# A change to a kernel

A Trainium2 kernel in raw Bass. Each change is traced through the code before it is run; then its result is given, and at the end why.

## The inputs

From the reference program:

~~~python
kernel_name = 'mk_recurrent_d1_jaxref_r8_d7aa6b'
~~~

The reference program's inputs, by name, type and shape:

~~~text
L0_attn_x: float32 [16, 512, 128]
L0_attn_conv_w: float32 [128, 1, 4]
L0_attn_conv_b: float32 [128]
L0_attn_W_r: float32 [128, 128]
L0_attn_b_r: float32 [128]
L0_attn_W_i: float32 [128, 128]
L0_attn_b_i: float32 [128]
L0_attn_log_a: float32 [128]
L0_attn_W_out: float32 [128, 128]
L0_attn_gamma: float32 [128]
L0_ffn_wqkv: float32 [2, 128, 1536]
L0_ffn_q_scale: float32 [2, 64]
L0_ffn_k_scale: float32 [2, 64]
L0_ffn_wo: float32 [2, 512, 128]
L0_ffn_ln_g: float32 [2, 128]
L0_ffn_ln_b: float32 [2, 128]
L0_ffn_w1: float32 [2, 128, 682]
L0_ffn_b1: float32 [2, 682]
L0_ffn_w2: float32 [2, 341, 128]
L0_ffn_b2: float32 [2, 128]
~~~

## The kernel

This version passes the check below. Parts that the changes do not touch are left out, as marked.

~~~python
from contextlib import ExitStack
import numpy as np
import concourse.bass as bass
from concourse import mybir
F32 = mybir.dt.float32
BF16 = mybir.dt.bfloat16
F32R = mybir.dt.float32r
ALU = mybir.AluOpType
ACT = mybir.ActivationFunctionType
AX = mybir.AxisListType.X
NB, L, D = 16, 512, 128
TPB = L // 128
NT = NB * TPB
DEPTH, HEADS, DH, WIN = 2, 8, 64, 64
# ... lines 15 to 20 left out
THREE = ((1, 0), (0, 1), (0, 0))
ATTN = "natural_log_exp_and_others"
MIXED = "gelu_and_others"
def program(nc, d, out):
    ctx = ExitStack()
    with ctx:
        def sb(name, shape, dt=F32):
            return ctx.enter_context(nc.sbuf_tensor(name, shape, dt))
        def sem(name):
            return ctx.enter_context(nc.semaphore(name))
        X = sb("X", [128, NB * L])
        A = sb("A", [128, NB * L])
        B = sb("B", [128, NB * L])
        wqkv = sb("wqkv", [128, 2, 3 * INNER], F32R)
        wo = sb("wo", [128, DEPTH, 4, 128])
        w1r = sb("w1r", [128, 2, 2 * HID], F32R)
        w2r = sb("w2r", [128, 2, 3, 128], F32R)
# ... lines 38 to 57 left out
        oT = sb("oT", [128, 4, L])
        norm = sb("norm", [128, 3 * L])
        slots = norm.rearrange("p (k n) -> p k n", k=3)
        h2, sq = [norm[:, 0:L], norm[:, 2 * L:3 * L]], norm[:, L:2 * L]
        msq, rt = norm[:, L:L + 128], norm[:, L + 128:L + 256]
        hsh = sb("hsh", [128, 2, L])
        side = sb("side", [128, 3, L])
        hT = sb("hT", [128, 2, 2, L], F32R)
        ps = ctx.enter_context(nc.psum_tensor("ps", [128, 8, 512], F32))
# ... lines 67 to 74 left out
        with ExitStack() as phase:
            room = sp_("room", [128, L])
            sp_("kept", [128, 2048 - L])
            hnr = sp_("hnr", [128, 2, 2, L], F32R)
            hxf = sp_("hxf", [128, 3, L])
            hxr = sp_("hxr", [128, 2, 2, 3, L], F32R)
        CB, BR, BI, LA = (cols[:, i:i + 1] for i in range(4))
        cw = [cols[:, 4 + j:5 + j] for j in range(4)]
        one, eps_ln, eps_rms, ln2x8, mln2, part = (cst[:, i:i + 1] for i in range(6))
        avg = part.to_broadcast([128, 32])
        ax, ez, u, dd, lnu, ru, half, nx, mx = (ab[:, i:i + 1] for i in range(9))
        hbr, hbi, whole = ab[:, 9:10], ab[:, 10:11], ab[:, 13:14]
        gpart = [ab[:, 11:12], ab[:, 12:13]]
        tq = [t1, t3]
        xr = [side[:, 0, :], side[:, 1, :]]
        xnb = side[:, 2, :]
        wk = [side[:, 0, :], side[:, 1, :]]
        wraw = B[:, 0:3 * INNER]
# ... lines 93 to 103 stand in the diff
        xd = d["x"].rearrange("b (t p) d -> b p t d", p=128)
        od = out.rearrange("b (t p) d -> b p t d", p=128)
        rows = nc.dram_tensor("rows", (DEPTH * NB, L), F32, kind="Internal").ap()
        def lcol(l, j):
            return cols[:, 8 + 9 * l + j:9 + 9 * l + j]
        def seq(buf, b):
            return buf[:, b * L:(b + 1) * L]
        def tiles(buf):
            return buf.rearrange("p (t d) -> p t d", t=TPB)
        def heads(buf):
            return buf.rearrange("p (h e) -> p h e", e=DH)
        def hit(i, first):
            b, r = divmod(i - first, 4)
            return b if r == 0 and 0 <= b < NB else None
        def due(i, first, ramp):
            b = hit(i, first)
            return [c for c in ramp if ramp[c] == i] + ([b] if b is not None and b not in ramp else [])
        STATS, ROOT, NORM, TURN, SHIFT = {1: -1, 2: 3}, {1: -1, 2: 4}, {1: -1, 2: 5}, {1: 0, 2: 6}, {1: 2, 2: 7}
        def gated(m, j):
            return gl[2] if m == 2 * NB - 1 and j == 2 else hxf[:, j, :]
# ... lines 124 to 127 left out
        def end_bank(b):
            return 7 if b < NB - 3 else 3 + b - (NB - 3)
        def moments(m, bank):
            first, second = ps[:, bank, 256:384], ps[:, bank, 384:512]
            return (first, second) if m % 2 == 0 else (second, first)
        def windows(t, w):
            k = (2 * t + w) % 5
            return slice(k, k + 2) if k < 4 else slice(0, 5, 4)
        def masks(t, w):
            if t == 0 and w == 0:
                return slice(0, 2)
            return slice(2, 4) if (2 * t + w) % 5 < 4 else slice(1, 3)
        def den(s):
# ... lines 141 to 149 stand in the diff
        s_out = [sem("s_out0"), sem("s_out1")]
        s_qkv, s_vm, s_sim, s_tpq, s_tpk, s_tpp, s_av = (
            sem(n_) for n_ in ("s_qkv", "s_vm", "s_sim", "s_tpq", "s_tpk", "s_tpp", "s_av"))
        s_wo, s_mom, s_tx, s_mmo, s_ug, s_ua, s_y, s_gr, s_gi, s_te, s_b1, s_wm = (
            sem(n_) for n_ in ("s_wo", "s_mom", "s_tx", "s_mmo", "s_ug", "s_ua", "s_y", "s_gr", "s_gi", "s_te", "s_b1", "s_wm"))
        s_sq, s_rr0, s_rr, s_PT, s_v, s_qk, s_o, s_e = (
            sem(n_) for n_ in ("s_sq", "s_rr0", "s_rr", "s_PT", "s_v", "s_qk", "s_o", "s_e"))
        s_x, s_sqh, s_m2, s_rv, s_rs, s_ln0, s_ln, s_ez, s_lnu, s_whi, s_hnhi, s_gl, s_r, s_ti, s_w2hi, s_hxhi, s_cv0, s_h0hi = (
            sem(n_) for n_ in ("s_x", "s_sqh", "s_m2", "s_rv", "s_rs", "s_ln0", "s_ln", "s_ez", "s_lnu", "s_whi",
                               "s_hnhi", "s_gl", "s_r", "s_ti", "s_w2hi", "s_hxhi", "s_cv0", "s_h0hi"))
        s_dec, s_rt0, s_rt, s_osq, s_rms0, s_rms, s_s, s_th = (
            sem(n_) for n_ in ("s_dec", "s_rt0", "s_rt", "s_osq", "s_rms0", "s_rms", "s_s", "s_th"))
        s_cst, s_tabm, s_t2, s_ss0, s_ss, s_nm, s_rd, s_kt, s_wlo, s_w2lo, s_h0, s_hxlo1 = (
            sem(n_) for n_ in ("s_cst", "s_tabm", "s_t2", "s_ss0", "s_ss", "s_nm", "s_rd", "s_kt", "s_wlo", "s_w2lo", "s_h0", "s_hxlo1"))
        s_bn, s_st, s_dcy, s_dk, s_xadd, s_vmax, s_var, s_b1g, s_gp, s_wc, s_gh, s_oa = (
            sem(n_) for n_ in ("s_bn", "s_st", "s_dcy", "s_dk", "s_xadd", "s_vmax", "s_var", "s_b1g", "s_gp", "s_wc", "s_gh", "s_oa"))
        s_hn = [sem("s_hn0"), sem("s_hn1")]
        s_hxf, s_xf, s_cv, s_xi, s_a2n, s_hs, s_osum, s_eg, s_em, s_eo = (
            sem(n_) for n_ in ("s_hxf", "s_xf", "s_cv", "s_xi", "s_a2n", "s_hs", "s_osum", "s_eg", "s_em", "s_eo"))
        s_zero, s_nmr, s_nrm, s_add, s_tn, s_pn, s_hi, s_h, s_hnlo, s_a2, s_in, s_hxlo, s_wlo1, s_tabm1, s_pm, s_po = (
            sem(n_) for n_ in ("s_zero", "s_nmr", "s_nrm", "s_add", "s_tn", "s_pn", "s_hi", "s_h", "s_hnlo", "s_a2", "s_in", "s_hxlo", "s_wlo1", "s_tabm1", "s_pm", "s_po"))
        def tensor(e):
            def mm(o, lhsT, rhs, start=True, stop=True):
                return e.matmul(o, lhsT, rhs, start=start, stop=stop, skip_group_check=True)
            def ln_turn(b, bank):
                e.wait_ge(s_nrm, b + 1)
                for t in range(TPB):
                    k = e.transpose(ps[:, bank, t * 128:(t + 1) * 128], xnb[:, t * 128:(t + 1) * 128], idf[:])
                k.then_inc(s_tx, 1)
            def product(o, b, t, n):
                for j, (p, q) in enumerate(THREE):
                    k = mm(o, hT[:, b % 2, p, t * 128:(t + 1) * 128], wqkv[:, q, n * 512:(n + 1) * 512], j == 0, j == 2)
                return k
            def qk_proj(l, i):
# ... lines 184 to 187 left out
                elif i == 0:
                    e.wait_ge(s_wlo1, 2)
# ... lines 190 to 197 left out
            def v_proj(l, i):
# ... lines 199 to 202 left out
                elif i == 0:
                    e.wait_ge(s_wlo1, 3)
# ... lines 205 to 230 left out
            def sims(l, i):
# ... lines 232 to 234 left out
                if n == 0:
                    e.wait_ge(s_mask, 48)
                if n:
                    e.wait_ge(s_rd, 2 * n)
                for hh, (p, _) in enumerate(HALF):
                    for w in range(2):
                        mm(ps[64 * w:64 * w + 64, 3 + hh, :].rearrange("p (c k) -> p c k", c=4), idb[p, p],
                           mask[p, masks(t, w), :].rearrange("p s k -> p (s k)").unsqueeze(1).to_broadcast([64, 4, 128]), True, False)
                for c in range(4):
                    for hh, (p, _) in enumerate(HALF):
                        for w in range(2):
                            k = mm(ps[64 * w:64 * w + 64, 3 + hh, c * 128:(c + 1) * 128].rearrange("p (s k) -> p s k", s=2),
# ... lines 247 to 249 left out
            def attend(l, i):
# ... lines 251 to 263 left out
                for c in range(4):
                    for w in range(2):
                        for hh in range(2):
                            V = Vn if w else Vs
                            h = 2 * c + hh
                            k = mm(ps[64 * hh:64 * hh + 64, 7, c * 128 + w * 64:c * 128 + w * 64 + 64],
                                   V[:, t, h * DH:(h + 1) * DH], PT[:, 4 * hh + c, 64 * w:64 * w + 64])
                k.then_inc(s_av, 1)
            def proj(l, i):
# ... lines 273 to 276 left out
                if i == 0:
                    e.wait_ge(s_wc, 2 * l + 2)
                    if l == 0:
                        e.wait_ge(s_wts, 32)
# ... lines 281 to 291 left out
                for c in range(4):
                    k = mm(ps[:, 2, t % 2 * 128:t % 2 * 128 + 128], wo[:, l, c, :], oT[:, c, t * 128:(t + 1) * 128], c == 0, c == 3)
                k.then_inc(s_wo, 1)
            def sums(l, b, bank):
                m = l * NB + b
                e.wait_ge(s_h2, 32 * (m + 1))
                e.wait_ge(s_sqh, m + 1)
                for j in range(4):
                    k = mm(ps[32 * j:32 * j + 32, bank, 256:512].rearrange("p (k n) -> p k n", k=2), avg,
                           slots[:, m % 2:m % 2 + 2, j * 128:(j + 1) * 128])
                k.then_inc(s_mom, 1)
            def w1_mean(l, h):
# ... lines 304 to 307 left out
                mm(ps[:, 2, 136:136 + HID], gpart[l].to_broadcast([128, 128]), w1h[h]).then_inc(s_wm, 1)
            def bias1(l):
                e.wait_ge(s_w1, 16 * (l + 1))
# ... lines 311 to 314 left out
                for h in range(2):
                    for j, (o, n) in enumerate(CH):
                        k = mm(ps[0:n, 2, 3 * h + j:3 * h + j + 1], w1[:, h * HID + o:h * HID + o + n], lcol(l, 1))
                k.then_inc(s_b1, 1)
            def rec_out(b):
                bank = rec_bank(b)
                e.wait_ge(s_hs, b + 1)
                a = seq(A, b)
                for t in range(TPB):
                    k = mm(ps[:, bank, t * 128:(t + 1) * 128], a[:, t * 128:(t + 1) * 128], wr[:, 2, :])
                k.then_inc(s_mmo, 2)
            def rec_out_half(b, u):
# ... lines 327 to 330 left out
                for t in range(2):
                    k = mm(ps[:, 2, 256 + t * 128:384 + t * 128], a[:, u * 256 + t * 128:u * 256 + (t + 1) * 128], wr[:, 2, :])
                k.then_inc(s_mmo, 1)
            def three(l, b, bank, o, n):
                for c, (p, q) in enumerate(THREE):
                    k = mm(ps[0:n, bank, :], w1r[:, q, o:o + n], hnr[:, b % 2, p, :], c == 0, c == 2)
# ... lines 337 to 357 left out
            def up(l, b):
                e.wait_ge(s_hnlo, l * NB + b + 1)
                for j in range(3):
                    up_gate(l, b, j)
                    up_in(l, b, j)
            def down(l, b):
                m = l * NB + b
                bank = down_bank(m)
                if b == 0:
                    e.wait_ge(s_w2lo, l + 1)
                if m == 2 * NB - 1:
                    e.wait_ge(s_hxf, 3 * m + 1)
                elif m == NB - 1:
# ... lines 371 to 376 stand in the diff
                    mm(ps[:, bank, :], w2r[0:n, 0, j, :], hxr[0:n, b % 2, 0, j, :], False, False)
                for j, (o, n) in enumerate(CH):
                    if m < 2 * NB - 1:
                        e.wait_ge(s_hxlo, 3 * m + j + 1)
                    else:
                        e.wait_ge(s_hxlo1, j + 1)
                    k = mm(ps[:, bank, :], w2r[0:n, 0, j, :], hxr[0:n, b % 2, 1, j, :], False, j == 2)
                k.then_inc(s_y, 1)
            def gates(b):
                e.wait_ge(s_cv, 3 * (b + 1))
                if b == 0:
                    e.wait_ge(s_o, NT)
                elif b == 2:
# ... lines 390 to 392 left out
                mm(ps[:, 7, :], wr[:, 0, :], cv[b % 2]).then_inc(s_gr, 1)
            def gates2(b):
                e.wait_ge(s_r, b + 1)
                mm(ps[:, 7, :], wr[:, 1, :], cv[b % 2]).then_inc(s_gi, 1)
# ... lines 397 to 408 left out
            def spin(n):
                for _ in range(n):
                    mm(ps[:, 4, :], zero[:, 0:128], zero)
# ... lines 412 to 414 left out
            e.wait_ge(s_idf, 16)
# ... lines 416 to 418 left out
            for l in range(DEPTH):
# ... lines 420 to 512 left out
        def scalar(e):
# ... lines 514 to 528 left out
            def ln_keep(b, bank):
# ... lines 530 to 532 left out
                act(seq(X, b), ps[:, bank, :], ACT.Copy).then_inc(s_x, 1)
# ... lines 534 to 564 left out
            def rec_scale(b):
                e.wait_ge(s_rms, 1)
                e.wait_ge(s_oa, 2 * b + 2)
                for t in range(TPB):
                    a = A[:, b * L + t * 128:b * L + (t + 1) * 128]
                    k = act(a, a, ACT.Copy, scale=ro[:, b, t:t + 1])
                k.then_inc(s_s, 1)
            def square_mean(l, b, bank):
                m = l * NB + b
                e.wait_ge(s_mom, m + 1)
                act(msq, moments(m, bank)[0], ACT.Square).then_inc(s_m2, 1)
# ... lines 576 to 583 left out
            def square_h(l, b):
                m = l * NB + b
                e.wait_ge(s_h2, 32 * (m + 1))
                if b == 0:
                    e.wait_ge(s_wlo, 4 + l)
                if m:
                    e.wait_ge(s_row, 16 * m)
# ... lines 591 to 605 left out
            def keep_p(l, i):
# ... lines 607 to 610 left out
                act(PT[:], ps[:, 5:7, :].rearrange("p s (g q) -> p (s g) q", g=4), ACT.Copy).then_inc(s_PT, 1)
# ... lines 612 to 620 left out
            def keep_v(l, i):
# ... lines 622 to 630 left out
                act(Vn[:, t, :], ps[:, 7, :], ACT.Copy).then_inc(s_v, 1)
            def keep_q(l, i):
# ... lines 633 to 636 left out
                act(qT[:], ps[:, 5, :].rearrange("p (c q) -> p c q", c=4), ACT.Copy).then_inc(s_qk, 1)
            def keep_o(l, i):
# ... lines 639 to 646 left out
                act(oT[:, :, t * 128:(t + 1) * 128], ps[:, 7, :].rearrange("p (c q) -> p c q", c=4),
                    ACT.Copy).then_inc(s_o, 1)
            def split_hn(l, b):
                m = l * NB + b
                e.wait_ge(s_hn[l], b + 1)
                if b > 1:
                    e.wait_ge(s_ua, 3 * (m - 1))
                act(hnr[:, b % 2, 0, :], seq(B, b), ACT.Copy).then_inc(s_hnhi, 1)
# ... lines 655 to 662 left out
            def split_hx(l, b, j):
                m, n = l * NB + b, CH[j][1]
                e.wait_ge(s_hxf, 3 * m + j + 1)
                if b == 0:
                    e.wait_ge(s_av, (l + 1) * NT)
                elif b > 1:
                    e.wait_ge(s_y, m - 1)
                act(hxr[0:n, b % 2, 0, j, :], gated(m, j)[0:n, :], ACT.Copy).then_inc(s_hxhi, 1)
# ... lines 671 to 696 left out
            def round_wqkv1(c):
                act(wqkv[:, 0, c * 512:(c + 1) * 512], wraw1[c], ACT.Copy).then_inc(s_whi, 1)
            def first_shift():
                act(hT[64:128, 0, :, 0:1], hsh[64:128, :, 0:1], ACT.Copy).then_inc(s_h0hi, 1)
                e.wait_ge(s_tx, 1)
                act(hT[0:64, 0, 0, :], ps[0:64, 2, :], ACT.Copy).then_inc(s_h0hi, 1)
                act(hT[64:128, 0, 0, 1:L], ps[64:128, 2, 0:L - 1], ACT.Copy).then_inc(s_h0hi, 1)
# ... lines 704 to 706 left out
            for c in range(3):
# ... lines 708 to 710 left out
                act(wqkv[:, 0, c * 512:(c + 1) * 512], wraw[:, c * 512:(c + 1) * 512], ACT.Copy).then_inc(s_whi, 1)
# ... lines 712 to 715 left out
            for l in range(DEPTH):
                if l:
                    e.preload_act_table_set(ATTN)
                for i in range(NT + 4):
# ... lines 720 to 759 left out
                        for b in due(i, 1, {0: 2}):
                            rec_decay(b)
                        for b in due(i, 2, {0: 4}):
                            rec_root1(b)
                        for b in due(i, 3, {0: 5}):
                            rec_root2(b)
                        if (b := hit(i, 9)) is not None:
                            square_h(l, b)
                        if NT < i < NT + 3:
                            rec_square(i - NT + NB - 3)
                    if i == 1:
                        keep_q(l, 0)
                        norm_rt(l, 1)
                    if i == 6:
                        e.wait_ge(s_wc, 2 * l + 2)
                        act(w1r[:, 0, :], w1, ACT.Copy).then_inc(s_whi, 1)
                    if i == (3 if l else 7):
# ... lines 777 to 783 stand in the diff
                    if i == NT + 2:
                        e.wait_ge(s_ss0, (l + 1) * NT)
                        split_hn(l, 1)
                    if l == 0 and i == NT:
                        e.wait_ge(s_qkv, NT)
                        e.wait_ge(s_wq1, 32)
                        round_wqkv1(0)
                        round_wqkv1(1)
                    if 0 <= i - 3 < NT:
                        keep_p(l, i - 3)
                    if 0 <= i - 2 < NT:
                        exps(l, i - 2, 0)
                    if l == 0 and i == NT + 1:
                        e.wait_ge(s_tx, NB)
                        conv(0)
                    if l == 0 and i == NT + 1:
                        e.wait_ge(s_dcy, 1)
                        act(ez, ax, ACT.Exp, scale=-1.0).then_inc(s_ez, 1)
                    if l == 0 and i == NT + 2:
                        e.wait_ge(s_dcy, 2)
                        act(lnu, u, ACT.Ln).then_inc(s_lnu, 1)
# ... lines 805 to 818 stand in the diff
                    if b == 1:
                        square_h(l, NB - 1)
                    if b < NB:
                        gelu(l, b, 2)
                    if b == NB - 1:
                        split_hx(l, b, 0)
                        if l:
                            split_hx(l, b, 1)
                            split_hx(l, b, 2)
                    if l == 0 and b == 3:
                        e.wait_ge(s_wq2, 16)
                        round_wqkv1(2)
                    if l == 0 and b < NB:
                        gates(b)
                        if b + 1 < NB:
                            conv(b + 1)
                        if b == NB - 1:
                            split_hx(l, b, 1)
# ... lines 837 to 845 stand in the diff
                        e.preload_act_table_set(ATTN)
                        log_var(l, NB - 1)
                        root_var(l, NB - 1)
                        e.preload_act_table_set(MIXED)
                    if l and 0 <= b - 2 < NB:
                        end_turn(b - 2)
                    if l and b == NB - 1:
                        rec_scale(b)
        def vector(e):
            def ts(o, a, s1, s2, op0, op1):
                return e.tensor_scalar(o, a, s1, s2, op0, op1)
            def ts1(o, a, s1, op0):
                return e.tensor_scalar(o, a, s1, None, op0)
            def set_decay(part):
                if part == 0:
                    e.wait_ge(s_mask, 48)
# ... lines 862 to 865 left out
                if part == 1:
# ... lines 867 to 872 left out
                    e.tensor_tensor(dd, ez, dd, ALU.subtract).then_inc(s_dk, 1)
# ... lines 874 to 896 left out
            def first_norm():
                e.wait_ge(s_ln, 1)
                for t in range(TPB):
                    k = ts(xnb[:, t * 128:(t + 1) * 128], tiles(xr[0])[:, t, :], mv[:, 0, t, 0:1], rst[:, t:t + 1],
                           ALU.subtract, ALU.mult)
                k.then_inc(s_nrm, 1)
            def first_rest():
                e.wait_ge(s_h0hi, 2)
                e.tensor_tensor(hT[0:64, 0, 1, :], ps[0:64, 2, :], hT[0:64, 0, 0, :].bitcast(F32), ALU.subtract).then_inc(s_h0, 1)
                e.wait_ge(s_h0hi, 3)
                e.tensor_tensor(hT[64:128, 0, 1, 1:L], ps[64:128, 2, 0:L - 1], hT[64:128, 0, 0, 1:L].bitcast(F32),
                                ALU.subtract).then_inc(s_h0, 1)
            def split_wqkv(c, x):
                n = slice(c * 512, (c + 1) * 512)
                e.wait_ge(s_whi, c + 1)
                e.tensor_tensor(wqkv[:, 1, n], x, wqkv[:, 0, n].bitcast(F32), ALU.subtract).then_inc(s_wlo, 1)
            def set_table(t):
                qv = qs0.rearrange("p (i s e) -> p i s e", i=2, s=2)
                if t == 0:
                    e.wait_ge(s_tab0, 16)
                    e.wait_ge(s_qks, 16)
                else:
                    e.wait_ge(s_tab, 16)
# ... lines 920 to 975 left out
            def proj_add(l, b, u, bank):
                m = l * NB + b
                x = X[:, b * L + u * 256:b * L + u * 256 + 256]
                e.wait_ge(s_wo, 4 * m + 2 * u + 2)
                if l == 0:
                    e.wait_ge(s_xa, 16 * (b + 1))
                e.tensor_tensor(x, ps[:, bank, 0:256], x, ALU.add).then_inc(s_xadd, 1)
            def variance(l, b, bank):
                m = l * NB + b
                both = moments(m, bank)[1]
# ... lines 986 to 988 left out
                e.tensor_tensor(rt, both, msq, ALU.subtract).then_inc(s_var, 1)
            def scale_h(b):
                m = NB + b
                e.wait_ge(s_rb, 16 * (m + 1))
                e.tensor_tensor(seq(B, b), h2[m % 2], seq(B, b), ALU.mult).then_inc(s_hn[1], 1)
            def centre_w1(l, h):
                e.wait_ge(s_wm, 2 * l + h + 1)
                e.scalar_tensor_tensor(w1h[h], w1h[h], lcol(l, 0), ps[:, 2, 136:136 + HID], ALU.mult, ALU.subtract).then_inc(s_wc, 1)
            def bias1(l):
                e.wait_ge(s_b1, l + 1)
                if l == 0:
                    e.wait_ge(s_mask, 48)
# ... lines 1001 to 1004 left out
            def rec_root(b):
                w = wk[b % 2]
                e.wait_ge(s_a2, b + 1)
                e.tensor_tensor(w, w, one.to_broadcast([128, L]), ALU.min).then_inc(s_a2n, 1)
# ... lines 1009 to 1020 left out
            def rec_gamma_half(b, u):
# ... lines 1022 to 1024 left out
                a = A[:, b * L + u * 256:b * L + u * 256 + 256].rearrange("p (t d) -> p t d", t=2)
                e.tensor_tensor(a, ps[:, 2, 256:512].rearrange("p (t d) -> p t d", t=2), gam[:].unsqueeze(1).to_broadcast([128, 2, 128]),
                                ALU.mult).then_inc(s_oa, 1)
            def hidden(l, b, j):
# ... lines 1029 to 1033 left out
                if m % NB and gated(m, j) is not gl[2]:
                    e.wait_ge(s_hxlo, 3 * (m - 1) + j + 1)
                e.scalar_tensor_tensor(gated(m, j)[0:n, :], ps[0:n, j, :], b1g[0:n, 0, j:j + 1], gl[j][0:n, :],
                                       ALU.add, ALU.mult).then_inc(s_hxf, 1)
            def split_last(j):
                m, n = 2 * NB - 1, CH[j][1]
                e.wait_ge(s_hxhi, 3 * m + j + 1)
                e.tensor_tensor(hxr[0:n, 1, 1, j, :], gated(m, j)[0:n, :], hxr[0:n, 1, 0, j, :].bitcast(F32),
                                ALU.subtract).then_inc(s_hxlo1, 1)
            def down_add(l, b):
                x = seq(X, b)
                e.wait_ge(s_y, l * NB + b + 1)
                e.scalar_tensor_tensor(x, ps[:, down_bank(l * NB + b), :], lcol(l, 2), x, ALU.add, ALU.add).then_inc(s_xf, 1)
            def conv(b):
                x, y = seq(A, b), cv[b % 2]
                for q, j in enumerate((2, 1, 0)):
# ... lines 1050 to 1053 left out
                    e.scalar_tensor_tensor(y[:, 3 - j:], x[:, :L - 3 + j], cw[j], y[:, 3 - j:], ALU.mult, ALU.add).then_inc(s_cv, 1)
# ... lines 1055 to 1066 left out
            def end_add(b):
# ... lines 1068 to 1071 left out
                else:
                    e.wait_ge(s_xz, 16)
# ... lines 1074 to 1091 left out
            for l in range(DEPTH):
                for i in range(NT + 4):
# ... lines 1094 to 1147 left out
                    if l == 0 and i == 2:
                        e.wait_ge(s_mask, 48)
                        ts1(gpart[0], lcol(0, 0), 1.0 / D, ALU.mult)
                        ts1(gpart[1], lcol(1, 0), 1.0 / D, ALU.mult).then_inc(s_gp, 1)
                    if l and i == 2:
                        down_add(0, NB - 1)
                        gates2(NB - 1)
                    if l and i == 3:
                        rec_root(0)
                    if l == 0 and NT < i < NT + 4:
                        set_decay(i - NT - 1)
                    if i == 7:
                        e.wait_ge(s_whi, 4 * l + 4)
# ... lines 1161 to 1167 stand in the diff
                        rec_sum(NB - 1)
                if l == 0:
                    e.wait_ge(s_gam, 16)
                    ts1(gam[:], gam[:], 0.5, ALU.mult).then_inc(s_gh, 1)
                proj_add(l, NB - 1, 1, 2)
                for b in range(NB + 3):
                    if b < NB:
                        for j in range(3):
                            hidden(l, b, j)
                        if l == 0 and b == NB - 1:
                            for p in range(3):
                                rotate(1, 0, p)
                            down_add(0, NB - 2)
# ... lines 1181 to 1204 left out
        def gpsimd(e):
            def tt(o, a, b_, op):
                return e.tensor_tensor(o, a, b_, op)
            def add_qk(l, i):
# ... lines 1209 to 1211 left out
                tt(r1[:], r1[:], t2[:], ALU.add).then_inc(s_add, 1)
            def scale_qk(l, i):
# ... lines 1214 to 1217 left out
                tt(v, v, rr[:].unsqueeze(2).to_broadcast([128, 16, DH]), ALU.mult).then_inc(s_tn, 1)
            def normalise(l, i, s):
# ... lines 1220 to 1222 left out
                tt(P[:, g, :], P[:, g, :], rden[:, g].unsqueeze(2).to_broadcast([128, 4, 128]), ALU.mult).then_inc(s_pn, 1)
            def ln_shift(b):
                e.wait_ge(s_ln, b + 1)
                e.wait_ge(s_nrm, b)
                tt(nmr[:], mv[:, b % 2, :, 0], rst[:], ALU.mult).then_inc(s_nmr, 1)
                e.wait_ge(s_nmr, 2 * b - 1)
                e.tensor_scalar(nmr[:], nmr[:], -1.0, None, ALU.mult).then_inc(s_nmr, 1)
            def shift_hi(l, b):
                m = l * NB + b
                e.wait_ge(s_hsh, 32 * m)
                if m > 1:
                    e.wait_ge(s_vm, 4 * m - 4)
                e.tensor_scalar(hT[:, b % 2, 0, :], hsh[:, b % 2, :], 1.0, 0.0, ALU.mult, ALU.add).then_inc(s_hi, 1)
            def shift_lo(l, b):
                m = l * NB + b
                e.wait_ge(s_hi, m)
                tt(hT[:, b % 2, 1, :], hsh[:, b % 2, :], hT[:, b % 2, 0, :].bitcast(F32), ALU.subtract).then_inc(s_h, 1)
            def rec_input(b):
                a = seq(A, b)
                e.wait_ge(s_rt, b + 1)
                tt(a, a, wk[b % 2], ALU.mult).then_inc(s_in, 1)
            def scale_h(b):
                e.wait_ge(s_rb, 16 * (b + 1))
                tt(seq(B, b), h2[b % 2], seq(B, b), ALU.mult).then_inc(s_hn[0], 1)
            def split_hn(l, b):
                m = l * NB + b
                e.wait_ge(s_hnhi, m + 1)
                tt(hnr[:, b % 2, 1, :], seq(B, b), hnr[:, b % 2, 0, :].bitcast(F32), ALU.subtract).then_inc(s_hnlo, 1)
# ... lines 1251 to 1256 stand in the diff
                n = slice(c * 512, (c + 1) * 512)
                e.wait_ge(s_whi, 4 + c + 1)
                tt(wqkv[:, 1, n], wraw1[c], wqkv[:, 0, n].bitcast(F32), ALU.subtract).then_inc(s_wlo1, 1)
            def set_tables1(i, s):
                qv = qs1.rearrange("p (i s e) -> p i s e", i=2, s=2)
                if i == 0 and s == 0:
                    e.wait_ge(s_tab, 32)
                    e.wait_ge(s_qks, 32)
                k = tt(tabl[:, i, :, s, :], tabl[:, i, :, s, :], qv[:, i, s, :].unsqueeze(1).to_broadcast([128, TPB, DH]), ALU.mult)
                if i and s:
                    k.then_inc(s_tabm1, 1)
            def end_scale(b):
                g = ge[b % 2]
                e.wait_ge(s_eg, b + 1)
                e.wait_ge(s_s, b + 1)
                tt(g, g, seq(A, b), ALU.mult).then_inc(s_pm, 1)
            def end_add(b):
# ... lines 1274 to 1279 left out
                tt(g, g, xe[b % 2], ALU.add).then_inc(s_po, 1)
# ... lines 1281 to 1285 left out
            for l in range(DEPTH):
# ... lines 1287 to 1289 left out
                for i in range(NT + 4):
# ... lines 1291 to 1315 left out
                    if l and i == 1:
                        e.wait_ge(s_y, NB)
# ... lines 1318 to 1326 left out
                for b in range(NB + 3):
                    if 0 <= b - 1 < (NB - 1 if l else NB):
                        for j in range(3):
                            split_hx(l, b - 1, j)
# ... lines 1331 to 1343 left out
                        shift_lo(1, 0)
                    if l and b == NB:
                        end_scale(NB - 3)
                        end_add(NB - 3)
                        end_add(NB - 2)
        def sync(e):
            def load_x(b, buf, k):
                e.dma_start(tiles(buf), xd[b]).then_inc(s_xin[k], 16)
            def load_tables(l, qs):
                e.dma_start(qs, d["qks"][:, l, :]).then_inc(s_qks, 16)
                if l == 0:
                    e.dma_start(tabl[:, :, 0, :, :], d["tab"][:, :, 0, :, :]).then_inc(s_tab0, 16)
                else:
                    e.dma_start(tabl[:], d["tab"]).then_inc(s_tab, 16)
            def load_w1(l):
                e.dma_start(w1, d["w1"][:, l, :]).then_inc(s_w1, 16)
            def load_w2(l):
                e.dma_start(w2, d["w2"][:, l]).then_inc(s_w2, 16)
            def shift_rows(o, x, landed):
                e.dma_start(o[0:64, :], x[0:64, :]).then_inc(landed, 16)
                e.dma_start(o[64:128, 1:L], x[64:128, 0:L - 1]).then_inc(landed, 16)
            def shift_h(l, b):
                m = l * NB + b
                if l == 0:
                    e.wait_ge(s_x, b + 1)
                else:
                    e.wait_ge(s_xf, b + 1)
                if m > 1:
                    e.wait_ge(s_hsh, 32 * (m - 1))
                if m > 2:
                    e.wait_ge(s_h, m - 2)
                if m:
                    shift_rows(hsh[:, b % 2, :], seq(X, b), s_hsh)
                if l == 0:
                    if b:
                        e.wait_ge(s_xa, 16 * b)
                    e.dma_start(seq(A, b), seq(X, b)).then_inc(s_xa, 16)
            def shift_h2(l, b):
# ... lines 1382 to 1385 left out
                if b == 1:
                    e.wait_ge(s_w2lo, l + 1)
                if m:
                    e.wait_ge(s_h2, 32 * m)
                if b > 1:
                    e.wait_ge(s_hn[l], b - 1)
                shift_rows(h2[m % 2], seq(X, b), s_h2)
            def keep_roots(l, b):
                m = l * NB + b
                e.wait_ge(s_rs, m + 1)
                e.dma_start(rows[m].rearrange("(j t) -> j t", j=4), rt[0:128:32, :]).then_inc(s_row, 16)
            def spread_roots(l, b):
                m = l * NB + b
                e.wait_ge(s_row, 16 * (m + 1))
                if m:
                    e.wait_ge(s_rb, 16 * m)
                if l:
                    e.wait_ge(s_hs, b + 1)
                elif b >= NB - 2:
                    e.wait_ge(s_wlo1, b - (NB - 2) + 1)
                e.dma_start(seq(B, b), rows[m].partition_broadcast(128)).then_inc(s_rb, 16)
            def shift_v(l, i):
                n, t = l * NT + i, i % TPB
                m = n // TPB
                e.wait_ge(s_v, n + 1)
                if m:
                    e.wait_ge(s_av, n - 3)
                if t == 0:
                    e.wait_ge(s_zero, l + 1)
                old, new = HALF[::-1] if 2 * t % 5 == 4 else HALF
# ... lines 1416 to 1421 stand in the diff
                if c == 2:
                    load_tables(0, qs0)
                e.dma_start(wraw[:, c * 512:(c + 1) * 512], d["wqkv"][:, 0, c * 512:(c + 1) * 512]).then_inc(s_wq0[c], 16)
            load_x(1, xr[1], 1)
            e.dma_start(tabl[:, :, 1:, :, :], d["tab"][:, :, 1:, :, :]).then_inc(s_tab, 16)
            for t_, n in ((idb, "idb"), (mask, "mask"), (cols, "cols")):
                e.dma_start(t_[:], d[n]).then_inc(s_mask, 16)
            for t_, n in ((wo, "wo"), (wr, "wr")):
                e.dma_start(t_[:], d[n]).then_inc(s_wts, 16)
            load_w1(0)
            load_w2(0)
            e.dma_start(gam[:], d["gamma"].partition_broadcast(128)).then_inc(s_gam, 16)
            e.wait_ge(s_nrm, 1)
            load_x(2, xr[0], 0)
            shift_h(0, 0)
            for l in range(DEPTH):
                for i in range(NT + 4):
                    if (b := hit(i, 12)) is not None:
                        spread_roots(l, b)
# ... lines 1441 to 1443 left out
                        shift_h2(l, b)
                    if (b := hit(i, 11)) is not None:
                        keep_roots(l, b)
                    if l == 0 and NT - 4 <= i < NT - 2:
                        c = i - (NT - 4)
                        e.dma_start(wraw1[c], d["wqkv"][:, 1, c * 512:(c + 1) * 512]).then_inc(s_wq1, 16)
                    for b in due(i, -6, {0: -1, 1: -1}) if l else due(i, -3, {0: -1, **TURN}):
                        shift_h(l, b)
                        if l == 0 and b < NB - 2:
                            e.wait_ge(s_nrm, b + 1)
                            load_x(b + 2, xr[b % 2], b % 2)
                shift_h2(l, NB - 1)
                spread_roots(l, NB - 2)
# ... lines 1457 to 1475 stand in the diff
                        if b < NB - 3:
                            e.wait_ge(s_eo, b + 1)
                        elif b < NB - 1:
                            e.wait_ge(s_po, b - (NB - 3) + 1)
                        else:
                            e.wait_ge(s_eo, NB - 2)
# ... lines 1482 to 1487 stand in the diff
            for k in range(2):
                e.wait_ge(s_out[k], 16 * (NB // 2))
        block = ctx.enter_context(nc.Block())
        @block.tensor
        def _(e):
            tensor(e)
        @block.scalar
        def _(e):
            scalar(e)
        @block.vector
        def _(e):
            vector(e)
        @block.gpsimd
# ... lines 1501 to 1505 left out
def constants():
    f = np.float32
    half = np.arange(0, DH, 2, dtype=f)
    inv = (f(1.0) / np.power(f(10000.0), half / f(DH), dtype=f)).astype(f)
    t = np.arange(L, dtype=f)
    fr = (t[:, None] * inv[None, :]).astype(f)
    fr = np.concatenate([fr, fr], -1).astype(np.float64)
    base = (half + f(0.4 * DH)) / f(1.4 * DH)
    power = (t - f(L // 2)) / f(WIN // 2)
    scale = np.power(base[None, :].astype(np.float64), power[:, None].astype(np.float64))
    scale = np.concatenate([scale, scale], -1)
    cos, sin = np.cos(fr), np.sin(fr)
    sgn = np.concatenate([-np.ones(32), np.ones(32)])[None, :]
    tab = np.stack([np.stack([8 * cos * scale, 8 * sin * scale * sgn], 1),
                    np.stack([cos / scale, sin / scale * sgn], 1)], 0)
    tab = tab.reshape(2, TPB, 128, 2, DH).transpose(2, 0, 1, 3, 4).astype(f)
    q = np.arange(64)[:, None]
    k = np.arange(128)[None, :]
    ok = ((k >= q) & (k <= q + 64)).reshape(64, 2, 64)
    first = ok & (np.arange(2)[None, :, None] == 1)
    mask = np.where(np.concatenate([first, ok], 1), f(0.0), f(-1e30))
    mask = np.concatenate([mask, mask], 0).astype(f)
    eye = np.eye(128, dtype=f)
    return tab, mask, eye
def kernel(**inputs):
    import ml_dtypes
    import concourse.bacc as bacc
    from concourse.bass_utils import run_bass_kernel_spmd as run
    a = {n.split("_", 2)[2]: np.ascontiguousarray(v) for n, v in inputs.items()}
    tab, mask, eye = constants()
# ... lines 1536 to 1542 stand in the diff
        for j, (o, n) in enumerate(CH):
# ... lines 1544 to 1549 stand in the diff
    feed = {
        "x": a["x"], "cols": cols, "idf": eye, "idb": eye.astype(ml_dtypes.bfloat16),
        "mask": mask.astype(ml_dtypes.bfloat16), "tab": tab,
        "wr": np.stack([a["W_r"].T, a["W_i"].T, a["W_out"].T], 1),
        "wqkv": a["wqkv"].transpose(1, 0, 2), "w1": a["w1"].transpose(1, 0, 2), "w2": w2,
        "wo": a["wo"].reshape(DEPTH, 4, 128, 128).transpose(2, 0, 1, 3),
        "gamma": a["gamma"], "qks": qks,
    }
    feed = {n: np.ascontiguousarray(v) for n, v in feed.items()}
    nc = bacc.Bacc("TRN2", target_bir_lowering=False, num_devices=1)
    d = {n: nc.dram_tensor(f"in_{n}", v.shape, mybir.dt.from_np(v.dtype), kind="ExternalInput").ap() for n, v in feed.items()}
    out = nc.dram_tensor("out_0", (NB, L, D), F32, kind="ExternalOutput").ap()
    program(nc, d, out)
    r = run(nc, [{f"in_{n}": v for n, v in feed.items()}], core_ids=[0])
    return r.results[0]["out_0"]
~~~

## The check

Each version is built for the chip and then run in the instruction-level simulator with its race detector on. The run must end, and the outputs must be finite and agree with the reference within bounds. A version can fail by a data race, a semaphore race, a deadlock, NaN or inf, wrong values, a read of memory that it has not written, or a refusal by the build. The simulator fills memory that was never written with NaN and refuses most reads of bytes that still belong to an earlier tile.

## Change 1, to the kernel above

~~~diff
--- before.py
+++ after.py
@@ -93,11 +93,12 @@
         qs0, qs1 = B[:, 2048:2304], oT[:, 2, 0:256]
         wraw1 = [B[:, (NB - 2) * L:(NB - 1) * L], B[:, (NB - 1) * L:], oT[:, 2, :]]
         gl = [side[:, 0, :], side[:, 1, :], room[:]]
+        lo2 = hT[:, 1, 0, :]
         ti = [oT[:, 0, :], oT[:, 1, :]]
         cv = [side[:, 2, :], oT[:, 3, :]]
         w1 = norm[:, 128:128 + 2 * HID]
         w1h = [norm[:, 128 + h * HID:128 + (h + 1) * HID] for h in range(2)]
-        w2 = norm[:, 3 * L - 384:3 * L].rearrange("p (j d) -> p j d", j=3)
+        w2 = norm[:, 2 * L:3 * L].rearrange("p (j d) -> p j d", j=4)
         xe = [oT[:, 0, :], oT[:, 1, :]]
         ge = [oT[:, 2, :], oT[:, 3, :]]
         gz, xz = side[:, 0, :], side[:, 1, :]
@@ -141,9 +142,9 @@
             return ps[:, 3 + s, 0:512:128]
         HALF = (slice(0, 64), 0), (slice(64, 128), 1)
         s_xin = [sem("s_xin0"), sem("s_xin1")]
-        s_xz, s_idf, s_tab0, s_tab, s_qks, s_mask, s_wts, s_w1, s_w2, s_gam, s_wq1, s_wq2, s_hsh, s_h2, s_xa, s_row, s_rb = (
+        s_xz, s_idf, s_tab0, s_tab, s_qks, s_mask, s_wts, s_w1, s_w2, s_gam, s_wq1, s_wq2, s_hsh, s_h2, s_xa, s_row, s_rb, s_pk = (
             sem(n_) for n_ in ("s_xz", "s_idf", "s_tab0", "s_tab", "s_qks", "s_mask", "s_wts", "s_w1", "s_w2", "s_gam", "s_wq1", "s_wq2", "s_hsh", "s_h2", "s_xa",
-                               "s_row", "s_rb"))
+                               "s_row", "s_rb", "s_pk"))
         s_wq0 = [sem(f"s_wq0{c}") for c in range(3)]
         s_vlo = [sem(f"s_vlo{t}") for t in range(TPB)]
         s_vhi = [sem(f"s_vhi{t}") for t in range(TPB)]
@@ -371,6 +372,16 @@
                     e.wait_ge(s_hxf, 3 * m + 3)
                 elif b:
                     e.wait_ge(s_xf, m)
+                if b < NB - 1:
+                    for j in range(2):
+                        e.wait_ge(s_hxhi, 3 * m + j + 1)
+                        e.wait_ge(s_hxlo, 3 * m + j + 1)
+                        for p, q in THREE:
+                            mm(ps[:, bank, :], w2r[:, q, j, :], hxr[:, b % 2, p, j, :], j == 0 and p > 0, False)
+                    e.wait_ge(s_pk, 48 * (l * (NB - 1) + b + 1))
+                    mm(ps[:, bank, :], w2r[:, 0, 2, :], hxr[:, b % 2, 0, 2, :], False, False)
+                    mm(ps[:, bank, :], w2r[0:127, 1, 2, :], hxr[0:127, b % 2, 1, 2, :], False, True).then_inc(s_y, 1)
+                    return
                 for j, (o, n) in enumerate(CH):
                     e.wait_ge(s_hxhi, 3 * m + j + 1)
                     mm(ps[:, bank, :], w2r[0:n, 1, j, :], hxr[0:n, b % 2, 0, j, :], j == 0, False)
@@ -777,7 +788,8 @@
                         e.wait_ge(s_w2, 16 * (l + 1))
                         if l:
                             e.wait_ge(s_y, NB)
-                        act(w2r[:, 0, :, :], w2, ACT.Copy).then_inc(s_w2hi, 1)
+                        act(w2r[:, 0, :, :], w2[:, 0:3, :], ACT.Copy)
+                        act(w2r[:, 1, 2, :], w2[:, 3, :], ACT.Copy).then_inc(s_w2hi, 1)
                     if i == NT + 1:
                         e.wait_ge(s_tpk, (l + 1) * NT)
                         split_hn(l, 0)
@@ -805,14 +817,8 @@
                 if l:
                     rec_rms()
                 for b in range(NB + 3):
-                    if 0 < b < NB:
-                        split_hx(l, b - 1, 0)
-                        split_hx(l, b - 1, 1)
                     if b < NB:
                         gelu(l, b, 0)
-                    if 0 < b < NB:
-                        split_hx(l, b - 1, 2)
-                    if b < NB:
                         gelu(l, b, 1)
                     if 1 < b + 1 < NB:
                         split_hn(l, b + 1)
@@ -837,9 +843,15 @@
                             split_hx(l, b, 2)
                             e.wait_ge(s_ua, 3 * NB)
                             square(1, 0)
+                    if b < NB - 1:
+                        split_hx(l, b, 0)
+                        split_hx(l, b, 1)
+                    if l == 0 and b < NB:
                         gates2(b)
                     if l and b < NB - 1:
                         rec_scale(b)
+                    if b < NB - 1:
+                        split_hx(l, b, 2)
                     if b == 1:
                         square_mean(l, NB - 1, 7)
                     if b == 2:
@@ -1161,7 +1173,8 @@
                         e.tensor_tensor(w1r[:, 1, :], w1, w1r[:, 0, :].bitcast(F32), ALU.subtract).then_inc(s_wlo, 1)
                     if i == (4 if l else 8):
                         e.wait_ge(s_w2hi, l + 1)
-                        e.tensor_tensor(w2r[:, 1, :, :], w2, w2r[:, 0, :, :].bitcast(F32), ALU.subtract).then_inc(s_w2lo, 1)
+                        e.tensor_tensor(w2r[:, 1, 0:2, :], w2[:, 0:2, :], w2r[:, 0, 0:2, :].bitcast(F32), ALU.subtract)
+                        e.tensor_tensor(w2r[0:85, 1, 2, :], w2[0:85, 2, :], w2r[0:85, 0, 2, :].bitcast(F32), ALU.subtract).then_inc(s_w2lo, 1)
                     if l == 0 and i == NT + 2:
                         conv(0)
                     if l and i == NT + 3:
@@ -1251,6 +1264,11 @@
             def split_hx(l, b, j):
                 m, n = l * NB + b, CH[j][1]
                 e.wait_ge(s_hxhi, 3 * m + j + 1)
+                if j == 2 and b < NB - 1:
+                    if l or b:
+                        e.wait_ge(s_pk, 48 * (l * (NB - 1) + b))
+                    tt(lo2[0:n, :], hxf[0:n, j, :], hxr[0:n, b % 2, 0, j, :].bitcast(F32), ALU.subtract).then_inc(s_hxlo, 1)
+                    return
                 tt(hxr[0:n, b % 2, 1, j, :], hxf[0:n, j, :], hxr[0:n, b % 2, 0, j, :].bitcast(F32),
                    ALU.subtract).then_inc(s_hxlo, 1)
             def split_wqkv1(c):
@@ -1416,6 +1434,15 @@
                 if t:
                     e.dma_start(Vs[old[0], t, :], Vn[64:128, t - 1, :]).then_inc(s_vlo[t], 16)
                 e.dma_start(Vs[new[0], t, :], Vn[0:64, t, :]).then_inc(s_vhi[t], 16)
+            def pack(l, b):
+                m = l * NB + b
+                e.wait_ge(s_hxhi, 3 * m + 3)
+                first, second = hxr[:, b % 2, 0, 2, :].bitcast(F32), hxr[:, b % 2, 1, 2, :].bitcast(F32)
+                rest = lo2.bitcast(F32)
+                e.dma_start(second[0:85, :], first[0:85, :]).then_inc(s_pk, 16)
+                e.wait_ge(s_hxlo, 3 * m + 3)
+                e.dma_start(first[85:128, :], rest[0:43, :]).then_inc(s_pk, 16)
+                e.dma_start(second[85:127, :], rest[43:85, :]).then_inc(s_pk, 16)
             load_x(0, xr[0], 0)
             e.dma_start(idf[:], d["idf"]).then_inc(s_idf, 16)
             for c in range(3):
@@ -1457,19 +1484,26 @@
                 if l == 0:
                     e.wait_ge(s_wo, 4 * NB)
                     e.dma_start(wraw1[2], d["wqkv"][:, 1, 1024:1536]).then_inc(s_wq2, 16)
-                    keep_roots(l, NB - 1)
-                    spread_roots(l, NB - 1)
-                    e.wait_ge(s_wlo1, 3)
-                    load_tables(1, qs1)
-                    for b in range(2):
-                        shift_h(1, b)
-                    e.wait_ge(s_hn[0], NB)
-                    load_w1(1)
-                    load_w2(1)
+                    for b in range(NB - 1):
+                        pack(l, b)
+                        if b == 2:
+                            keep_roots(l, NB - 1)
+                            spread_roots(l, NB - 1)
+                        if b == 4:
+                            e.wait_ge(s_wlo1, 3)
+                            load_tables(1, qs1)
+                            shift_h(1, 0)
+                        if b == 6:
+                            e.wait_ge(s_hn[0], NB)
+                            load_w1(1)
+                            load_w2(1)
+                    shift_h(1, 1)
                 else:
                     e.wait_ge(s_wo, 8 * NB)
                     for b in range(2):
                         load_x(b, xe[b], b)
+                    for b in range(3):
+                        pack(l, b)
                     keep_roots(l, NB - 1)
                     spread_roots(l, NB - 1)
                     for b in range(NB):
@@ -1482,6 +1516,8 @@
                         e.dma_start(od[b], tiles(ge[b % 2] if b < NB - 1 else gz)).then_inc(s_out[b % 2], 16)
                         if b + 3 < NB:
                             load_x(b + 2, xe[b % 2], b % 2)
+                        if b + 3 < NB - 1:
+                            pack(l, b + 3)
                         if b == NB - 4:
                             e.wait_ge(s_hxf, 6 * NB - 1)
                             e.dma_start(tiles(xz), xd[NB - 1]).then_inc(s_xz, 16)
@@ -1536,7 +1572,7 @@
     cols = np.zeros((128, 32), np.float32)
     cols[:, 0], cols[:, 1], cols[:, 2], cols[:, 3] = a["conv_b"], a["b_r"], a["b_i"], a["log_a"]
     cols[:, 4:8] = a["conv_w"][:, 0, :]
-    w2 = np.zeros((128, DEPTH, 3, 128), np.float32)
+    w2 = np.zeros((128, DEPTH, 4, 128), np.float32)
     for l in range(DEPTH):
         c = cols[:, 8 + 9 * l:17 + 9 * l]
         c[:, 0], c[:, 1], c[:, 2] = a["ln_g"][l], a["ln_b"][l], a["b2"][l]
@@ -1544,6 +1580,8 @@
             c[:n, 3 + j] = a["b1"][l, o:o + n]
             c[:n, 6 + j] = a["b1"][l, HID + o:HID + o + n]
             w2[:n, l, j, :] = a["w2"][l, o:o + n, :]
+        w2[85:128, l, 2, :] = a["w2"][l, 256:299, :]
+        w2[85:127, l, 3, :] = a["w2"][l, 299:341, :]
     qks = np.stack([a["q_scale"], a["k_scale"]], 1)
     qks = np.stack([qks, np.concatenate([qks[..., 32:], qks[..., :32]], -1)], 2)
     qks = np.broadcast_to(qks.reshape(1, DEPTH, 4 * DH), (128, DEPTH, 4 * DH))
~~~

### Trace

1. The hunks in order.
 - Aliases: `lo2 = hT[:, 1, 0, :]` is new. `w2` grows from norm columns 1152:1536 (three slices) to 1024:1536 (four).
 - Semaphore `s_pk` is added.
 - `down`: for b < 15 there are six matmuls for j = 0, 1 and two packed ones for j = 2, behind `s_pk`.
 - Scalar, w2r: two ACT copies, the second filling `w2r[:, 1, 2, :]`.
 - Scalar, MLP loop: `split_hx(l, b, ·)` moves from iteration b+1 into iteration b, with j = 2 after `gates2` or `rec_scale`.
 - Vector: the low part of w2r is built in two pieces.
 - Pool: `split_hx` with j = 2, b < 15 writes `lo2` after waiting on `s_pk`.
 - Sync: `pack` issues three DMAs of +16 each. In layer 0 the packs interleave with roots, tables and weights. In layer 1 packs 0..2 come first, and pack(b+3) follows store b.
 - Host: w2 has four slices with extra rows 85:128 and 85:127.

2. Is the packed algebra right? CH[2] is rows 256:341, n = 85. `first` holds hi in 0:85 and lo[0:43] in 85:128. Its weights are w2hi rows 256:341 and then 256:299. `second` holds hi in 0:85 and lo[43:85] in 85:127. Its weights are w2lo in 0:85 and w2hi rows 299:341. That sums hi·hi, lo·hi and hi·lo once each. The start flag `j == 0 and p > 0` is true only for THREE[0] = (1, 0), the first matmul issued. Values agree.

3. Does the wider w2 overlap anything live? w1 occupies 128:810, msq and rt 512:768, h2[1] 1024:1536. Only h2[1] is shared, as before. `shift_h2` at b == 1 waits `s_w2lo`, and `load_w2(1)` waits `s_hn[0]` at 16. The ACT copies sit in one strict FIFO with the increment on the later one. Vector rewrites `w2r[0:85, 1, 2, :]` after `s_w2hi`. Row 127 of that slice is not read, since the matmul stops at 127. The layer 1 rewrite of w2r waits `s_y` at 16.

4. Are the DMA operands legal? Both sides are viewed as F32, so no cast is asked of the SP queue, and partitions come from dim 0. The Trainium skill does not say whether a builder wants a rounding producer for an F32R matmul operand. The moved bits were already written as F32R by ACT or Pool.

5. Can a pack overwrite a slot still being read? ACT `split_hx` waits `s_y, m - 1` for b > 1, so down(b-2) is complete before `s_hxhi` reaches 3m+3, the value pack needs. Slot b % 2 is then free. The first and second DMAs touch disjoint partitions of `first`. The slot reuse holds.

6. Is `lo2` free? In layer 0, ACT waits `s_av` at 64 before the first hi split, so all reads of hT[:, 1] are over. For layer 1, `shift_hi(1, 1)` needs `s_hsh` at 544, and `shift_h(1, 1)` is now issued after pack(0, 14). Issue is not completion, though Pool at i == 1 waits `s_y, NB`, which follows down(0, 14) and its `s_pk`. The position of `shift_hi(1, 1)` is in lines left out, so this stays unsettled.

7. Can the new sync order deadlock? `keep_roots(15)` needs `s_rs`, which ACT produces around its iteration 2, after split_hx(2, 2), so pack(2) can go first. After pack(4), sync waits `s_wlo1` at 3. After pack(6), it waits `s_hn[0]` at 16. The Pool positions of `split_wqkv1(2)` and `scale_h(15)` are left out, so no cycle can be shown. In layer 1, pack(3) follows store 0, which needs `s_eo` at 1. Printed lines show no dependence of that on down(3).

8. Count `s_pk`. Pack k contributes 48, and no other instruction touches it. Pool's `split_hx(b, 2)` waits for 48·(15l + b), meant as "packs up to b-1 landed". `down(b)` waits for 48·(15l + b + 1). Can a later pack supply part of that total? Pack(b+1) opens with `e.wait_ge(s_hxhi, 3 * m + 3)` and at once issues `second[0:85] <- first[0:85]` with +16 on `s_pk`. It does not first wait for earlier `s_pk` counts.

9. Layer 1, b = 0 and 1, where sync runs the packs back to back. `s_pk` starts at 720 after fifteen layer 0 packs. Pack(1, 0) brings it to 768, the target of down(1, 0) and of Pool's split_hx(1, 1, 2). Suppose 16 increments of its last DMA, lo[43:85], are outstanding: the count is 752. If pack(1, 1)'s first DMA lands, 752 + 16 = 768. Both waits pass while rows 85:127 of `second` are stale and `lo2` is still being read. The skill's DMA page states that in-flight DMAs sharing one semaphore can fill each other's count, and that completion is not FIFO per issuing engine.

10. Does something else hold pack(1, 1) back? It needs `s_hxhi` = 3·17 + 3 = 54. ACT's split_hx(1, 1, 2) waits `s_hxf` = 54 and has no `s_y` wait, since b is 1. For a middle b it waits `s_y, m - 1`, which covers only down(b-2). Vector's hidden(1, 1, 2) waits `s_hxlo` at 3·16 + 3 = 51, which Pool gives before pack(1, 0)'s later DMAs are even issued. None of these waits reads `s_pk`.

11. Could tensor order close it? In layer 0, split_hx(b, 2) follows ACT's `gates2(b)`, which may imply down(b-1); the tensor loop is left out. In layer 1 the call before it is `rec_scale`, waiting `s_oa`. That comes from `rec_gamma_half`, which reads bank 2 columns 256:512, a bank the MLP uses for hidden j = 2; it therefore appears to belong to the attention phase and orders nothing about down. Vector does `hidden(l, b, j)` before `down_add(0, NB - 2)` at b = 15, so up(b) appears to run ahead of down(b-1). The printed code leaves the two packs unordered.

12. For comparison, other counted DMA streams guard themselves: `shift_h2` waits `s_h2, 32 * m`, `spread_roots` waits `s_rb, 16 * m`, and `shift_h` waits `s_xa, 16 * b`, each before adding more. Only `pack` omits this.

13. Weighing. Packed algebra, weights and slot reuse hold. Hidden Pool positions leave some deadlock risk, and the F32R views some build risk. The fault shown by printed lines is `s_pk`: waits of 48·k can be met by the first DMA of the next pack in place of the last DMA of the current one. The stale reads follow from it, so the forecast is a semaphore race, in layer 1 if not already in layer 0.

Verdict before the run: it fails with a semaphore race (chance of passing: 27 in 100).

### Result

The version failed with a data race.

~~~text
RaceCondition: Single-core race (core 0)
WRITE(norm) without proper synchronization with prior op WRITE(norm) which is DVE instruction #9, but this WRITE is only synchronized with DVE instructions through #0. The current op is SDMA packets on HWDGE queue of SP (qSPDynamicHW) engines 0,1,2,3,4,5,6,7,8,9,10,11,12,13,14,15 (#15 on engine 0).
Prior Instruction I-18360 : DVE Memset out=[dt.float32@norm_set+99328:[[1536, 64], [1, 1]]] mode=Const constant=0 
Current Instruction I-24902 :  SP DMACopy out=[dt.float32@norm_set+1024:[[1536, 128], [1, 512]]] in=[dt.float32@in_w2_set:[[1024, 128], [1, 512]]] queue=qSPDynamicHW mode=Copy oob_is_err=True cce_op=AluOpType.bypass single_packet=False ant_dge_precooked=True  update:S[s_w2]+=16
~~~

## Trying a fix

Both message lines name norm: the DVE Memset starts at 99328 = 64 * 1536 + 1024, so it zeroes partitions 64:128 of column 1024; SP's load fills columns 1024:1536. That column is `h2[1]`'s first, which `shift_rows` never writes for partitions 64:128. Widening `w2` to `norm[:, 2 * L:3 * L]` took it in; 1152:1536 missed it. Waiting for the memset alone would leave weights in place of zeros. Slices 0 to 2 return to their columns. Slice 3 moves to 896:1024, above w1's end at 810, inside `sq`; only ACT reads it there, so `square_h` gets a wait on `s_w2hi`. Columns 1025:1536 hold one too few. Also mended: `pack`'s missing `s_pk` wait (step 8), and the unawaited lo2 read before `shift_h(1, 1)` (step 6).

~~~diff
--- before.py
+++ after.py
@@ -99,5 +99,6 @@
         w1 = norm[:, 128:128 + 2 * HID]
         w1h = [norm[:, 128 + h * HID:128 + (h + 1) * HID] for h in range(2)]
-        w2 = norm[:, 2 * L:3 * L].rearrange("p (j d) -> p j d", j=4)
+        w2 = norm[:, 3 * L - 384:3 * L].rearrange("p (j d) -> p j d", j=3)
+        w2x = norm[:, 2 * L - 128:2 * L]
         xe = [oT[:, 0, :], oT[:, 1, :]]
         ge = [oT[:, 2, :], oT[:, 3, :]]
@@ -598,4 +599,5 @@
                 if b == 0:
                     e.wait_ge(s_wlo, 4 + l)
+                    e.wait_ge(s_w2hi, l + 1)
                 if m:
                     e.wait_ge(s_row, 16 * m)
@@ -786,9 +788,9 @@
                         act(w1r[:, 0, :], w1, ACT.Copy).then_inc(s_whi, 1)
                     if i == (3 if l else 7):
-                        e.wait_ge(s_w2, 16 * (l + 1))
+                        e.wait_ge(s_w2, 32 * (l + 1))
                         if l:
                             e.wait_ge(s_y, NB)
                         act(w2r[:, 0, :, :], w2[:, 0:3, :], ACT.Copy)
-                        act(w2r[:, 1, 2, :], w2[:, 3, :], ACT.Copy).then_inc(s_w2hi, 1)
+                        act(w2r[:, 1, 2, :], w2x, ACT.Copy).then_inc(s_w2hi, 1)
                     if i == NT + 1:
                         e.wait_ge(s_tpk, (l + 1) * NT)
@@ -1377,5 +1379,6 @@
                 e.dma_start(w1, d["w1"][:, l, :]).then_inc(s_w1, 16)
             def load_w2(l):
-                e.dma_start(w2, d["w2"][:, l]).then_inc(s_w2, 16)
+                e.dma_start(w2, d["w2"][:, l, 0:3, :]).then_inc(s_w2, 16)
+                e.dma_start(w2x, d["w2"][:, l, 3, :]).then_inc(s_w2, 16)
             def shift_rows(o, x, landed):
                 e.dma_start(o[0:64, :], x[0:64, :]).then_inc(landed, 16)
@@ -1437,4 +1440,6 @@
             def pack(l, b):
                 m = l * NB + b
+                if l or b:
+                    e.wait_ge(s_pk, 48 * (l * (NB - 1) + b))
                 e.wait_ge(s_hxhi, 3 * m + 3)
                 first, second = hxr[:, b % 2, 0, 2, :].bitcast(F32), hxr[:, b % 2, 1, 2, :].bitcast(F32)
@@ -1498,4 +1503,5 @@
                             load_w1(1)
                             load_w2(1)
+                    e.wait_ge(s_pk, 48 * (NB - 1))
                     shift_h(1, 1)
                 else:
~~~

No load writes column 1024 any more, so the memset's zeros survive and the reported pair is gone. Each layer's two loads add 32 to `s_w2`, which the wait counts. The `s_w2hi` wait is met by ACT's own earlier copy. Each pack now starts after the earlier counts are complete. Left-out lines may still use columns 896:1024, and the interleaved packs may deadlock or race with hidden Pool, ACT or tensor work, so a pass is only somewhat likely. Chance of passing: 62 in 100.

The patched version passed the check.

The pass confirms that the reported pair is gone; no chip ran it. The zero survives, so the fault is cured. "No load writes column 1024 any more" is too wide: `shift_rows` still loads it on partitions 0:64, and only the weights left it. The waits in `pack`, `square_h` and before `shift_h(1, 1)` were not tested alone. They give up overlap of successive packs and an earlier `shift_h(1, 1)`. That the read of `lo2` was "unawaited" is not shown: step 6 left it unsettled, because the place of `shift_hi(1, 1)` is in lines left out.

## Why change 1 failed

A byte that is set once and skipped by every reload must keep its value until its last read; after any other writer it must be set again before it is read. The rule comes from the code. The memset itself stands in left-out lines, so that it is not repeated is inferred. Before the change, slices that started at 1152, and `w1` at 128, spared the first columns of `h2[1]` and `h2[0]`, which `shift_rows` skips on partitions 64:128. A chip would be harmed in either order (not run): weights would replace the zeros that odd blocks read, or the memset, if it landed after the load and before ACT's copy, would zero 64 weights. `load_w2(1)` would overwrite the zero again.

The trace in hindsight. Step 3 went wrong: "Only h2[1] is shared, as before." The old slices shared columns 1152:1536 only; the new ones add 1024:1152. Step 3 checked when `h2[1]` is reloaded and assumed that a reload rewrites every byte. The printed `e.dma_start(o[64:128, 1:L], x[64:128, 0:L - 1])` leaves the first column out, so something outside must hold it at zero.

Steps 8 to 12 describe another hazard, which the reported message neither confirms nor refutes. The sum 720 + 16 + 16 + 16 = 768 is right, and the Trainium skill's page on DMA supports the concern about in-flight DMAs that share a semaphore. The increment of the next pack's first DMA is ordered neither after the wait nor after the increments that the wait counts, as far as the printed lines show. The hazard is likely real, but no run tested it alone. The patched version does not have it: `pack` first waits for the full earlier `s_pk` total. The last sentence of step 12, "Only `pack` omits this", is too wide: `keep_roots` adds to `s_row` with no wait on `s_row` of its own, and the three loads that share `s_mask` are issued with no wait between them. Step 13 ranked that hazard first because step 3 had closed the overlap.

To carry over. When a staging alias grows inside a shared buffer, list the added columns and find every byte there that is set once and skipped by later partial writes, such as the zero column of a shifted copy; waits on the reload do not protect it.
